# A change to a kernel

A Trainium2 kernel in raw Bass. Each change is traced through the code before it is run; then its result is given, and at the end why.

## The inputs

The reference program's inputs, by name, type and shape:

~~~text
x: float32 [8, 128, 512]
itok_B_2_6: int32 [8]
L0_cond_W_gate: float32 [1376, 512]
L0_cond_W_up: float32 [1376, 512]
L0_cond_W_down: float32 [512, 1376]
L0_cond_A_gate: float32 [1, 16, 16, 512]
L0_cond_B_gate: float32 [1, 16, 1376, 16]
L0_cond_A_up: float32 [1, 16, 16, 512]
L0_cond_B_up: float32 [1, 16, 1376, 16]
L0_cond_A_down: float32 [1, 16, 16, 1376]
L0_cond_B_down: float32 [1, 16, 512, 16]
L0_ffn_ln_w: float32 [512]
L0_ffn_gate_w: float32 [1792, 512]
L0_ffn_up_w: float32 [1792, 512]
L0_ffn_down_w: float32 [512, 1792]
~~~

## The kernel

This version passes the check below. Lines that stand in the diff are not repeated here, as marked.

~~~python
from contextlib import ExitStack
import concourse.bass as bass
from concourse import mybir
TOK, H, R, RANK, B = 1024, 512, 16, 16, 8
P = 128
KT = H // P
FC, FF = 11, 14
NT = FC + FF
PAIRS = B // 2
CH = 512
PT = 2 * P
# ... lines 12 to 18 stand in the diff
    ds = bass.ds
    ctx = ExitStack()
    with ctx:
        def sb(name, shape, dt, where=ctx):
            return where.enter_context(nc.sbuf_tensor(name, shape, dt))
        def sem(name):
            return ctx.enter_context(nc.semaphore(name))
        raw_gu = sb("raw_gu", [P, 2, 2, H], f32)
        raw_d = sb("raw_d", [P, 2, H], f32)
        wgu = sb("wgu", [P, 2, 2, 2, H], f32r)
        xT = sb("xT", [P, 2, KT, TOK], f32r)
        wd = sb("wd", [P, FF * 2 * H], f32r)
        pb = sb("pb", [P, FF * 2 * PT], f32r)
        tok = sb("tok", [P, 4, H], f32)
        silu = sb("silu", [P, 2, CH], f32)
        tadd = sb("tadd", [32, 2, PT], f32)
        tsum = sb("tsum", [32, 2, PT], f32)
        mask = sb("mask", [32, 2, PT], f32)
        ident = sb("ident", [P, P], f32)
        lnw = sb("lnw", [P, KT], f32)
        stat = sb("stat", [P, 8], f32)
        idx = sb("idx", [1, B], i32)
        with ExitStack() as early:
            act_c = sb("act_c", [P, FC * TOK], f32, early)
            ad = sb("ad", [P, FC, P], f32r, early)
            ad_raw = sb("ad_raw", [P, B, FC * RANK], f32, early)
        act_f = sb("act_f", [P, FF * TOK], f32)
# ... lines 46 to 74 stand in the diff
        s_agu_ld, s_bgu_ld = sem("agu_loaded"), [sem("bgu_loaded_0"), sem("bgu_loaded_1")]
        s_ad_ld, s_bd_ld = sem("ad_loaded"), sem("bd_loaded")
        s_st_ld = [sem("stack_loaded_even"), sem("stack_loaded_odd")]
        s_hi = {n: sem(f"{n}_hi") for n in ("x", "w", "wd", "agu", "bgu", "ad", "bd", "act", "nx", "t")}
        s_split = {n: sem(f"{n}_split") for n in ("x", "w", "wd", "agu", "bgu", "ad", "bd", "act", "nx")}
        s_gate, s_up = sem("gate_ready"), sem("up_ready")
        s_silu, s_act = sem("silu_done"), sem("act_done")
        s_t, s_tadd, s_tsum, s_tmask, s_tsplit = (sem(n) for n in (
            "t_ready", "tadd_done", "tsum_done", "tmask_done", "t_split"))
        s_pb_used = sem("act_pair_used")
        s_y = sem("y_ready")
        s_ss, s_var, s_std, s_inv = (sem(n) for n in ("squares_done", "var_done", "std_done", "inv_done"))
        s_newton = sem("newton_steps")
        s_y_taken = sem("y_taken")
        s_tr, s_nraw = sem("transposed"), sem("nraw_done")
        s_xr_ld, s_out = [sem("xrow_loaded_0"), sem("xrow_loaded_1")], [sem("out_stored_0"), sem("out_stored_1")]
        block = ctx.enter_context(nc.Block())
        def v32(ap):
            return ap.bitcast(f32)
        def w_loads(i, c):
            return i + (c + 1) // 2
        def wd_loads(i, c):
            return i + c // 2 + 1
        def over_tiles(eng, first, last, body):
            twos = (last - first + 1) // 2
            if twos > 1:
                with eng.Fori(0, twos) as i:
                    body(i, first)
                    body(i, first + 1)
                first += 2 * twos
            for c in range(first, last + 1):
                body(0, c)
        @block.sync
        def _(sp):
            def load_w(i, c):
                n = 2 * i + c
                if not (isinstance(n, int) and n < 2):
                    sp.wait_ge(s_split["w"], 2 * n - 2)
                sp.dma_start(raw_gu[:, c % 2, :, :], wgu_in[ds(n, 1), :, :].rearrange(
                    "o p (g f) -> (o p) g f", g=2)).then_inc(s_w_ld[c % 2], 16)
            def load_wd(i, c):
                n = 2 * i + c
                if not (isinstance(n, int) and n < 1):
                    sp.wait_ge(s_split["wd"], n)
                sp.dma_start(raw_d[:, c % 2, :], wd_in[ds(n, 1), :, :].rearrange(
                    "o p h -> (o p) h")).then_inc(s_wd_ld[c % 2], 16)
# ... lines 121 to 130 stand in the diff
                sp.dma_start(x_raw[:, k, 0:CH], xT_in[:, k, 0:CH]).then_inc(s_x_ld[0][k], 16)
            sp.dma_start(raw_gu[:, 0, 1, :], wgu_in[0, :, H:2 * H]).then_inc(s_w0_ld[1], 16)
            sp.dma_start(lnw[:, :], lnw_in[:, :]).then_inc(s_lnw, 16)
            sp.wait_ge(s_idx, 16)
            which = [sp.value_load(idx[0:1, b:b + 1], min_val=0, max_val=R - 1) for b in range(B)]
# ... lines 136 to 154 stand in the diff
            for rep in range(3):
                for b in range(B):
# ... lines 157 to 169 stand in the diff
                load_w(i, c + 1)
                load_wd(i, c)
            over_tiles(sp, FC, NT - 2, tile_d)
            load_wd(0, NT - 1)
            for t in range(2):
                sp.wait_ge(s_y_taken, 8)
                sp.dma_start(tok[:, 2 + t, :], x_in[t * P:t * P + P, :]).then_inc(s_xr_ld[t], 16)
            def store(q, t):
                sp.wait_ge(s_y_taken, 2 * q + t + 9)
                sp.dma_start(out[ds(q * PT + t * P, P), :], tok[:, 2 + t, :]).then_inc(s_out[t], 16)
            with sp.Fori(0, PAIRS - 1) as q:
                for t in range(2):
                    store(q, t)
                    sp.wait_ge(s_out[t], 16 * q + 16)
                    sp.dma_start(tok[:, 2 + t, :], x_in[ds(q * PT + PT + t * P, P), :]).then_inc(s_xr_ld[t], 16)
            for t in range(2):
                store(PAIRS - 1, t)
            for t in range(2):
                sp.wait_ge(s_out[t], 16 * PAIRS)
        @block.gpsimd
        def _(pool):
            nc.gpsimd.memset(ident[:, :], 0.0).then_inc(s_memset, 1)
            nc.gpsimd.memset(mask[:, :, :], LORA_SCALE).then_inc(s_memset, 1)
            nc.gpsimd.memset(v32(ad[:, :, :]), 0.0).then_inc(s_const, 1)
            pool.wait_ge(s_memset, 2)
            nc.gpsimd.affine_select(out=ident[:, :], in_=ident[:, :], compare_op=ALU.not_equal, fill=1.0,
                                    base=0, pattern=[[-1, P]], channel_multiplier=1).then_inc(s_const, 1)
            nc.gpsimd.affine_select(out=mask[:, :, 0:P], in_=mask[:, :, 0:P], compare_op=ALU.is_ge, fill=0.0,
                                    base=RANK - 1, pattern=[[0, 2], [0, P]], channel_multiplier=-1
                                    ).then_inc(s_const, 1)
            nc.gpsimd.affine_select(out=mask[:, :, P:PT], in_=mask[:, :, P:PT], compare_op=ALU.is_ge, fill=0.0,
                                    base=-RANK, pattern=[[0, 2], [0, P]], channel_multiplier=1
                                    ).then_inc(s_const, 1)
        @block.scalar
        def _(a):
            def hi(name, out, raw):
# ... lines 206 to 212 stand in the diff
                if not (isinstance(i, int) and c < 2):
                    a.wait_ge(s_up, 4 * i + 2 * c - 2)
                for g in range(2):
                    hi("w", wgu[:, c % 2, g, 0, :], raw_gu[:, c % 2, g, :])
            def hi_wd(i, c, base):
                a.wait_ge(s_wd_ld[c % 2], 16 * wd_loads(i, c))
                hi("wd", wd[:, ds((2 * i + c - base) * 2 * H, H)], raw_d[:, c % 2, :])
            def do_silu(i, c, chunk):
                n = 2 * i + c
                a.wait_ge(s_gate, 2 * n + chunk + 1)
                if not (isinstance(n, int) and n < 1):
                    a.wait_ge(s_act, 2 * n - 2 + chunk + 1)
                nc.scalar.activation(silu[:, chunk, :], bank[2 * chunk][:, :], ACT.Silu).then_inc(s_silu, 1)
            def t_parts(m, banks):
                a.wait_ge(s_t, m + 1)
                for j, (src, row) in enumerate(banks):
                    ins = nc.scalar.activation(tadd[:, j, :], src[row:row + 32, 0:PT], ACT.Copy)
                ins.then_inc(s_tadd, 1)
            def act_pair(q, tiles, act, before):
                for ft in tiles:
                    if before is not None and ft == FF - 1:
                        a.wait_ge(s_y, 2 * q + 8)
# ... lines 235 to 246 stand in the diff
            hi_x(0)
            a.wait_ge(s_w0_ld[1], 16)
            hi("w", wgu[:, 0, 1, 0, :], raw_gu[:, 0, 1, :])
            a.wait_ge(s_agu_ld, 16 * B)
            agu_out = agu.rearrange("p q k (s g b r) -> p q k s g b r", s=2, g=2, b=2)
            agu_in4 = agu_raw.rearrange("p (q b) g k r -> p q b g k r", b=2)
# ... lines 253 to 275 stand in the diff
                do_silu(i, c, 0)
                do_silu(i, c, 1)
            over_tiles(a, 1, FC - 2, lambda i, c: tile(i, c, 0))
            hi_w(0, FC)
# ... lines 280 to 290 stand in the diff
            a.wait_ge(s_bd_ld, 16 * 3 * B)
            a.wait_ge(s_up, 2 * FC)
            hi("bd", bd, bd_raw)
            def norm(q, t):
                m = 2 * q + t
                a.wait_ge(s_y, m + 1)
                nc.scalar.activation(silu[:, 0, :], Y_BANK[t][:, :], ACT.Square,
                                     accum_out=stat[:, 0:1]).then_inc(s_ss, 1)
                a.wait_ge(s_var, m + 1)
                nc.scalar.activation(stat[:, 2:3], stat[:, 1:2], ACT.Sqrt).then_inc(s_std, 1)
            def hi_nx(q, t):
                m = 2 * q + t
                a.wait_ge(s_nraw, m + 1)
                hi("nx", xT[:, 0, :, ds(m * P, P)], silu[:, 1, :].rearrange("p (k n) -> p k n", k=KT))
            def pair_b(q, last):
                t_parts(PAIRS + q, [(T_BANK, 64)])
# ... lines 307 to 320 stand in the diff
            pair_b(PAIRS - 1, True)
            over_tiles(a, FC, NT - 2, lambda i, c: tile(i, c, FC))
            hi_wd(0, NT - 1, FC)
            do_silu(0, NT - 1, 0)
            a.wait_ge(s_act, 2 * NT - 1)
            act_pair(0, range(FF), act_f, None)
            do_silu(0, NT - 1, 1)
            a.wait_ge(s_act, 2 * NT)
            with a.Fori(1, PAIRS) as q:
                act_pair(q, range(FF), act_f, PAIRS * FC + (q - 1) * (FF - 1))
        @block.vector
        def _(v):
            def sub(out, raw, part):
                return nc.vector.tensor_tensor(out, raw, v32(part), ALU.subtract)
            def lo(name, count, out, raw, part):
                v.wait_ge(s_hi[name], count)
                sub(out, raw, part).then_inc(s_split[name], 1)
            def lo_x(c):
                for k in range(KT):
                    cols = slice(c * CH, (c + 1) * CH)
                    lo("x", KT * c + k + 1, xT[:, 1, k, cols], x_raw[:, k, cols], xT[:, 0, k, cols])
            def lo_w(i, c, g):
                lo("w", 4 * i + 2 * c + g + 1, wgu[:, c % 2, g, 1, :], raw_gu[:, c % 2, g, :],
                   wgu[:, c % 2, g, 0, :])
            def lo_wd(i, c, base):
                n = 2 * i + c
                at = (n - base) * 2 * H
                lo("wd", n + 1, wd[:, ds(at + H, H)], raw_d[:, c % 2, :], wd[:, ds(at, H)])
            def do_act(i, c, chunk, act, base):
                n = 2 * i + c
                v.wait_ge(s_up, 2 * n + chunk + 1)
                v.wait_ge(s_silu, 2 * n + chunk + 1)
                nc.vector.tensor_tensor(act[:, ds((n - base) * TOK + chunk * CH, CH)], silu[:, chunk, :],
                                        bank[2 * chunk + 1][:, :], ALU.mult).then_inc(s_act, 1)
            def t_whole(m, banks, out):
                k = len(banks)
                v.wait_ge(s_tadd, m + 1)
                if not (isinstance(m, int) and m < 1):
                    v.wait_ge(s_tsplit, m)
                for j, (src, row) in enumerate(banks):
                    ins = nc.vector.tensor_tensor(tsum[:, j, :], src[row:row + 32, 0:PT], tadd[:, j, :], ALU.add)
                ins.then_inc(s_tsum, 1)
                v.wait_ge(s_tsum, m + 1)
                nc.vector.tensor_tensor(tsum[:, 0:k, :], tsum[:, 0:k, :], mask[:, 0:k, :], ALU.mult
                                        ).then_inc(s_tmask, 1)
                v.wait_ge(s_hi["t"], m + 1)
                whole = tsum[:, :, :] if k == 2 else tsum[:, 0, :]
                nc.vector.tensor_copy(out[32:64], v32(out[0:32]))
                sub(out[64:96], whole, out[0:32]).then_inc(s_tsplit, 1)
            def act_pair(q, tiles, act, count):
# ... lines 371 to 382 stand in the diff
            lo_w(0, 0, 1)
            agu_out = agu.rearrange("p q k (s g b r) -> p q k s g b r", s=2, g=2, b=2)
            agu_in4 = agu_raw.rearrange("p (q b) g k r -> p q b g k r", b=2)
            for g in range(2):
# ... lines 387 to 407 stand in the diff
                lo_wd(i, c, base)
                do_act(i, c, 0, act, base)
                do_act(i, c, 1, act, base)
            over_tiles(v, 1, FC - 2, lambda i, c: tile(i, c, act_c, 0))
            lo_w(0, FC, 0)
# ... lines 413 to 420 stand in the diff
            v.wait_ge(s_lnw, 16)
            def norm(q, t):
                m = 2 * q + t
                v.wait_ge(s_ss, m + 1)
                nc.vector.tensor_scalar(stat[:, 1:2], stat[:, 0:1], 1.0 / H, NORM_EPS, ALU.mult, ALU.add
                                        ).then_inc(s_var, 1)
                v.wait_ge(s_std, m + 1)
                nc.vector.reciprocal(stat[:, 3:4], stat[:, 2:3]).then_inc(s_inv, 1)
                v.wait_ge(s_inv, m + 1)
                steps = [
                    lambda: nc.vector.tensor_scalar(stat[:, 4:5], stat[:, 3:4], stat[:, 3:4], stat[:, 1:2],
                                                    ALU.mult, ALU.mult),
                    lambda: nc.vector.tensor_scalar(stat[:, 5:6], stat[:, 4:5], -0.5, 1.5, ALU.mult, ALU.add),
                    lambda: nc.vector.tensor_tensor(stat[:, 6:7], stat[:, 3:4], stat[:, 5:6], ALU.mult),
                ]
                for k, step in enumerate(steps):
                    step().then_inc(s_newton, 1)
                    v.wait_ge(s_newton, 3 * m + k + 1)
                nc.vector.tensor_scalar(tok[:, t, :], Y_BANK[t][:, :], stat[:, 6:7], None, ALU.mult
                                        ).then_inc(s_y_taken, 1)
            def lo_nx(q, t):
# ... lines 442 to 462 stand in the diff
            pair_b(PAIRS - 1, True)
            over_tiles(v, FC, NT - 2, lambda i, c: tile(i, c, act_f, FC))
            lo_wd(0, NT - 1, FC)
            do_act(0, NT - 1, 0, act_f, FC)
            act_pair(0, range(FF), act_f, PAIRS * FC)
            do_act(0, NT - 1, 1, act_f, FC)
            def add_x(q, t):
                v.wait_ge(s_xr_ld[t], 16 * q + 16)
                v.wait_ge(s_y, 2 * q + t + 9)
                nc.vector.tensor_tensor(tok[:, 2 + t, :], tok[:, 2 + t, :], Z_BANK[t][:, :], ALU.add
                                        ).then_inc(s_y_taken, 1)
            with v.Fori(0, PAIRS - 1) as q:
                add_x(q, 0)
                act_pair(q + 1, range(FF), act_f, PAIRS * FC + (q + 1) * FF)
                add_x(q, 1)
            add_x(PAIRS - 1, 0)
            add_x(PAIRS - 1, 1)
        @block.tensor
# ... lines 481 to 500 stand in the diff
            def t_gate_up(q):
                for k in range(KT):
                    for r in range(2):
                        ins = mm(bank[4 + q][:, 0:PT], agu[:, q, k, :], xT[:, r, k, q * PT:(q + 1) * PT],
                                 start=(k == 0 and r == 0), stop=(k == KT - 1 and r == 1))
                ins.then_inc(s_t, 1)
            pe.wait_ge(s_split["w"], 1)
            project(0, 0, 0, True, first=1)
            pe.wait_ge(s_split["w"], 2)
            project(0, 1, 0, True)
            pe.wait_ge(s_split["agu"], 4)
            t_gate_up(0)
            t_gate_up(1)
# ... lines 514 to 520 stand in the diff
            project(0, 1, 1, True)
# ... lines 522 to 544 stand in the diff
                    ins = mm(bank_y[:, :], pb_t[:, ft, s, t * P:(t + 1) * P], wd_t[:, ft, r, :],
                             start=(ft == 0 and s == 0 and r == 0), stop=False)
                return ins
            def lora_down(q, t):
                mm(Y_BANK[t][:, :], td[:, t * P:(t + 1) * P], bd[:, ds(q, 1), :].rearrange("p o h -> p (o h)"),
# ... lines 550 to 557 stand in the diff
                if not first:
# ... lines 559 to 576 stand in the diff
                        if first:
# ... lines 578 to 595 stand in the diff
                for t in range(2):
                    pe.wait_ge(s_y_taken, 2 * q + t + 7)
                    for ft in range(FF):
                        if t == 0:
                            pe.wait_ge(s_split["act"], PAIRS * FC + q * FF + ft + 1)
                        for s, r in PASSES:
                            ins = mm(Z_BANK[t][:, :], pb_t[:, ft, s, t * P:(t + 1) * P], wd_t[:, ft, r, :],
                                     start=(ft == 0 and s == 0 and r == 0), stop=(ft == FF - 1 and s == 1))
                        if ft == FF - 1:
                            ins.then_inc(s_y, 1)
                        elif t == 1:
                            ins.then_inc(s_pb_used, 1)
def kernel(**inputs):
    import numpy as np
    import concourse.bacc as bacc
    from concourse.bass_utils import run_bass_kernel_spmd
    def arr(name):
        return np.asarray(inputs[name])
    def pad_rows(w, rows):
        return np.concatenate([w, np.zeros((rows - w.shape[0],) + w.shape[1:], w.dtype)], 0)
    def gate_up(gate, up, tiles):
        both = np.stack([pad_rows(gate, tiles * P), pad_rows(up, tiles * P)])
        return both.reshape(2, tiles, P, KT, P).transpose(1, 4, 0, 3, 2).reshape(tiles, P, 2 * H)
    def down(w, tiles):
        return pad_rows(w.T, tiles * P).reshape(tiles, P, H)
    x = arr("x").reshape(TOK, H)
    a_gu = np.stack([arr("L0_cond_A_gate")[0], arr("L0_cond_A_up")[0]])
    b_gu = np.stack([arr("L0_cond_B_gate")[0], arr("L0_cond_B_up")[0]])
    b_gu = np.concatenate([b_gu, np.zeros((2, R, FC * P - b_gu.shape[2], RANK), b_gu.dtype)], 2)
    a_d = arr("L0_cond_A_down")[0]
    a_d = np.concatenate([a_d, np.zeros((R, RANK, FC * P - a_d.shape[2]), a_d.dtype)], 2)
    feeds = {
        "xT_in": x.T.reshape(KT, P, TOK).transpose(1, 0, 2),
        "x_in": x,
        "idx_in": arr("itok_B_2_6").reshape(1, B),
        "wgu_in": np.concatenate([gate_up(arr("L0_cond_W_gate"), arr("L0_cond_W_up"), FC),
# ... lines 632 to 638 stand in the diff
    }
    feeds = {k: np.ascontiguousarray(v) for k, v in feeds.items()}
    nc = bacc.Bacc("TRN2", target_bir_lowering=False, num_devices=1, dynamic_dma_scratch_size=1024)
    args = [nc.dram_tensor(k, v.shape, mybir.dt.from_np(v.dtype), kind="ExternalInput").ap()
            for k, v in feeds.items()]
    out = nc.dram_tensor("out", (TOK, H), mybir.dt.float32, kind="ExternalOutput").ap()
    build(nc, *args, out)
    r = run_bass_kernel_spmd(nc, [feeds], core_ids=[0])
    return r.results[0]["out"].reshape(B, P, H)
~~~

## The check

Each version is built for the chip and then run in the instruction-level simulator with its race detector on. The run must end, and the outputs must be finite and agree with the reference within bounds. A version can fail by a data race, a semaphore race, a deadlock, NaN or inf, wrong values, a read of memory that it has not written, or a refusal by the build. The simulator fills memory that was never written with NaN and refuses most reads of bytes that still belong to an earlier tile.

## Change 1, to the kernel above

~~~diff
--- before.py
+++ after.py
@@ -12,7 +12,7 @@
 KS = 96
 NORM_EPS = 1e-5
 LORA_SCALE = 0.5
-AD_CUT = 6
+B_CUT = 2 * 2 * P
 def build(nc, xT_in, x_in, idx_in, wgu_in, wd_in, agu_in, bgu_in, ad_in, bd_in, lnw_in, out):
     f32, f32r, i32 = mybir.dt.float32, mybir.dt.float32r, mybir.dt.int32
     ALU, ACT = mybir.AluOpType, mybir.ActivationFunctionType
@@ -46,29 +46,29 @@
         wd_t = wd[:, :].rearrange("p (t s h) -> p t s h", t=FF, s=2)
         pb_t = pb[:, :].rearrange("p (t s n) -> p t s n", t=FF, s=2)
         agu = wd[:, 9 * 2 * H:11 * 2 * H].rearrange("p (q k m) -> p q k m", q=PAIRS, k=KT)
-        stack = wd[0:KS, 11 * 2 * H:13 * 2 * H].rearrange("p (y q g f) -> p y q g f", y=2, q=PAIRS, g=2)
+        stack = wd[0:KS, 11 * 2 * H:13 * 2 * H].rearrange("p (y q m) -> p y q m", y=2, q=PAIRS)
         bd = wd[0:KS, 11 * 2 * H:13 * 2 * H].rearrange("p (q h) -> p q h", q=PAIRS)
         td = wd[0:KS, 13 * 2 * H:13 * 2 * H + PT]
-        bgu = pb[:, 0:4 * FC * P].rearrange("p (s g f) -> p s g f", s=2, g=2)
+        bgu = pb[:, 0:4 * FC * P].rearrange("p (s m) -> p s m", s=2)
         tgu01 = wd[0:KS, 13 * 2 * H:14 * 2 * H].rearrange("p (q g n) -> p q g n", q=2, g=2)
         tgu23 = pb[0:KS, 12 * 2 * PT:14 * 2 * PT].rearrange("p (q g n) -> p q g n", q=2, g=2)
         def tgu(q):
             return (tgu01 if q < 2 else tgu23)[:, q % 2]
         ad_hl = ad[:, :, :].rearrange("p t (s b r) -> p t s b r", s=2, b=4)
         agu_raw = act_c[:, 3 * TOK:4 * TOK].rearrange("p (b g k r) -> p b g k r", b=B, g=2, k=KT)
-        bgu_raw = act_c[:, 4 * TOK:4 * TOK + 2 * FC * P].rearrange("p (g f) -> p g f", g=2)
+        bgu_raw = act_c[:, 4 * TOK:4 * TOK + 2 * FC * P]
         x_raw = act_c[:, 7 * TOK:11 * TOK].rearrange("p (k n) -> p k n", k=KT)
         bd_raw = tok[0:KS, :, :]
         bank = [ctx.enter_context(nc.psum_tensor(f"bank{i}", [P, CH], f32)) for i in range(8)]
         T_BANK = bank[4]
-        Y_BANK = [bank[5], bank[2]]
-        TR_BANK = [bank[6], bank[7]]
+        Y_BANK = [bank[5], bank[7]]
+        TR_BANK = bank[6]
         Z_BANK = [bank[4], bank[5]]
         s_idx = sem("idx_loaded")
         s_lnw = sem("lnw_loaded")
         s_const = sem("consts_made")
         s_memset = sem("memset_done")
-        s_x_ld = [[sem(f"x_loaded_{c}{k}") for k in range(KT)] for c in range(2)]
+        s_x_ld = [[sem(f"x_loaded_{c}{k}") for k in range(KT if c == 0 else 2)] for c in range(2)]
         s_w0_ld = [sem("gate0_loaded"), sem("up0_loaded")]
         s_w_ld = [sem("w_loaded_even"), sem("w_loaded_odd")]
         s_wd_ld = [sem("wd_loaded_even"), sem("wd_loaded_odd")]
@@ -121,10 +121,9 @@
             def load_stack(i, c):
                 n = 2 * i + c
                 for rep, part in enumerate((0, 1, 0)):
-                    for q in range(PAIRS):
-                        sp.dma_start(v32(stack[32 * rep:32 * rep + 32, c % 2, q]),
-                                     v32(bgu[32 * q:32 * q + 32, part, :, ds(n * P, P)])
-                                     ).then_inc(s_st_ld[c % 2], 16)
+                    sp.dma_start(v32(stack[32 * rep:32 * rep + 32, c % 2]),
+                                 v32(bgu[:, part, ds(n * 2 * P, 2 * P)]).rearrange("(q r) m -> r q m", q=PAIRS)
+                                 ).then_inc(s_st_ld[c % 2], 16)
             sp.dma_start(idx[:, :], idx_in[:, :]).then_inc(s_idx, 16)
             sp.dma_start(raw_gu[:, 0, 0, :], wgu_in[0, :, 0:H]).then_inc(s_w0_ld[0], 16)
             for k in range(KT):
@@ -136,19 +135,25 @@
             for b in range(B):
                 sp.dma_start(agu_raw[:, b], agu_in[ds(which[b], 1)].rearrange(
                     "o p (g k r) -> (o p) g k r", g=2, k=KT)).then_inc(s_agu_ld, 16)
-            for part, (lo, hi) in enumerate(((0, 2 * P), (2 * P, FC * P))):
-                if part == 1:
-                    for k in range(KT):
-                        sp.dma_start(x_raw[:, k, CH:TOK], xT_in[:, k, CH:TOK]).then_inc(s_x_ld[1][k], 16)
-                    load_w(0, 1)
+            for k in range(0, KT, 2):
+                sp.dma_start(x_raw[:, k:k + 2, CH:TOK], xT_in[:, k:k + 2, CH:TOK]).then_inc(s_x_ld[1][k // 2], 16)
+            def load_b(part, lo, hi):
                 for b in range(B):
-                    sp.dma_start(bgu_raw[RANK * b:RANK * b + RANK, :, lo:hi],
-                                 bgu_in[ds(which[b], 1), :, :, lo:hi].rearrange("o r g f -> (o r) g f")
+                    sp.dma_start(bgu_raw[RANK * b:RANK * b + RANK, lo:hi],
+                                 bgu_in[ds(which[b], 1), :, lo:hi].rearrange("o r m -> (o r) m")
                                  ).then_inc(s_bgu_ld[part], 16)
+            load_b(0, 0, B_CUT)
+            load_w(0, 1)
             sp.wait_ge(s_split["bgu"], 1)
             load_stack(0, 0)
             load_stack(0, 1)
+            load_b(1, B_CUT, 2 * FC * P)
             load_wd(0, 0)
+            load_w(0, 2)
+            sp.wait_ge(s_split["bgu"], 2)
+            sp.wait_ge(s_up, 2)
+            load_stack(0, 2)
+            load_wd(0, 1)
             for b in range(B):
                 sp.dma_start(ad_raw[:, b, :], ad_in[ds(which[b], 1)].rearrange("o p f -> (o p) f")
                              ).then_inc(s_ad_ld, 16)
@@ -157,13 +162,12 @@
                     row = 32 * rep + RANK * (b % 2)
                     sp.dma_start(bd_raw[row:row + RANK, b // 2, :],
                                  bd_in[ds(which[b], 1)].rearrange("o r h -> (o r) h")).then_inc(s_bd_ld, 16)
-            sp.wait_ge(s_split["bgu"], 2)
             def tile_a(i, c):
                 load_w(i, c + 1)
                 load_wd(i, c)
                 sp.wait_ge(s_up, 4 * i + 2 * c)
                 load_stack(i, c + 1)
-            over_tiles(sp, 1, FC - 2, tile_a)
+            over_tiles(sp, 2, FC - 2, tile_a)
             load_w(0, FC)
             load_wd(0, FC - 1)
             def tile_d(i, c):
@@ -206,7 +210,8 @@
                 nc.scalar.activation(out, raw, ACT.Copy).then_inc(s_hi[name], 1)
             def hi_x(c):
                 for k in range(KT):
-                    a.wait_ge(s_x_ld[c][k], 16)
+                    if c == 0 or k % 2 == 0:
+                        a.wait_ge(s_x_ld[c][k // (1 + c)], 16)
                     hi("x", xT[:, 0, k, c * CH:(c + 1) * CH], x_raw[:, k, c * CH:(c + 1) * CH])
             def hi_w(i, c):
                 a.wait_ge(s_w_ld[c % 2], 16 * w_loads(i, c))
@@ -235,12 +240,10 @@
                     elif before is not None:
                         a.wait_ge(s_pb_used, before + ft + 1)
                     hi("act", pb_t[:, ft, 0, :], act[:, ds(q * PT + ft * TOK, PT)])
-            def ad_pair(q, lo, n):
+            def ad_pair(q):
                 for b in range(2):
-                    ins = nc.scalar.activation(
-                        ad_hl[:, lo:lo + n, 0, b, :],
-                        ad_raw[:, ds(2 * q + b, 1), lo * RANK:(lo + n) * RANK].rearrange(
-                            "p o (t r) -> p (o t) r", r=RANK), ACT.Copy)
+                    ins = nc.scalar.activation(ad_hl[:, :, 0, b, :], ad_raw[:, ds(2 * q + b, 1), :].rearrange(
+                        "p o (t r) -> p (o t) r", r=RANK), ACT.Copy)
                 ins.then_inc(s_hi["ad"], 1)
             a.wait_ge(s_w0_ld[0], 16)
             hi("w", wgu[:, 0, 0, 0, :], raw_gu[:, 0, 0, :])
@@ -253,23 +256,23 @@
             for g in range(2):
                 for b in range(2):
                     hi("agu", agu_out[:, :, :, 0, g, b, :], agu_in4[:, :, b, g, :, :])
+            hi_x(1)
             a.wait_ge(s_bgu_ld[0], 16 * B)
-            hi("bgu", bgu[:, 0, :, 0:2 * P], bgu_raw[:, :, 0:2 * P])
-            hi_x(1)
+            hi("bgu", bgu[:, 0, 0:B_CUT], bgu_raw[:, 0:B_CUT])
             def t_gate_up(q):
                 t_parts(q, [(bank[4 + q], 64), (bank[4 + q], 96)])
                 a.wait_ge(s_tmask, q + 1)
                 nc.scalar.activation(tgu(q)[0:32], tsum[:, :, :], ACT.Copy).then_inc(s_hi["t"], 1)
             t_gate_up(0)
             t_gate_up(1)
-            hi_w(0, 1)
-            a.wait_ge(s_bgu_ld[1], 16 * B)
-            hi("bgu", bgu[:, 0, :, 2 * P:FC * P], bgu_raw[:, :, 2 * P:FC * P])
             t_gate_up(2)
             t_gate_up(3)
-            hi_wd(0, 0, 0)
+            hi_w(0, 1)
             do_silu(0, 0, 0)
             do_silu(0, 0, 1)
+            a.wait_ge(s_bgu_ld[1], 16 * B)
+            hi("bgu", bgu[:, 0, B_CUT:], bgu_raw[:, B_CUT:])
+            hi_wd(0, 0, 0)
             def tile(i, c, base):
                 hi_w(i, c + 1)
                 hi_wd(i, c, base)
@@ -280,11 +283,10 @@
             hi_wd(0, FC - 1, 0)
             do_silu(0, FC - 1, 0)
             for y in range(2):
-                a.wait_ge(s_st_ld[y], 16 * 12 * (FC // 2 + 1 - y))
+                a.wait_ge(s_st_ld[y], 16 * 3 * (FC // 2 + 1 - y))
             a.wait_ge(s_ad_ld, 16 * B)
             a.wait_ge(s_const, 4)
-            ad_pair(0, 0, AD_CUT)
-            ad_pair(0, AD_CUT, FC - AD_CUT)
+            ad_pair(0)
             a.wait_ge(s_act, 2 * FC - 1)
             act_pair(0, range(FC), act_c, None)
             do_silu(0, FC - 1, 1)
@@ -307,14 +309,13 @@
                 a.wait_ge(s_tmask, PAIRS + q + 1)
                 nc.scalar.activation(td[0:32], tsum[:, 0, :], ACT.Copy).then_inc(s_hi["t"], 1)
                 if not last:
-                    act_pair(q + 1, range(0, AD_CUT), act_c, q * FC)
-                    ad_pair(q + 1, 0, AD_CUT)
+                    ad_pair(q + 1)
+                    act_pair(q + 1, range(0, 4), act_c, q * FC)
                 norm(q, 0)
                 if not last:
-                    act_pair(q + 1, range(AD_CUT, FC), act_c, q * FC)
-                    ad_pair(q + 1, AD_CUT, FC - AD_CUT)
+                    act_pair(q + 1, range(4, FC), act_c, q * FC)
+                norm(q, 1)
                 hi_nx(q, 0)
-                norm(q, 1)
                 hi_nx(q, 1)
             with a.Fori(0, PAIRS - 1) as q:
                 pair_b(q, False)
@@ -371,12 +372,11 @@
                 for ft in tiles:
                     lo("act", count + ft + 1, pb_t[:, ft, 1, :], act[:, ds(q * PT + ft * TOK, PT)],
                        pb_t[:, ft, 0, :])
-            def ad_pair(q, lo_t, n, count):
-                v.wait_ge(s_hi["ad"], count)
+            def ad_pair(q):
+                v.wait_ge(s_hi["ad"], q + 1)
                 for b in range(2):
-                    ins = sub(ad_hl[:, lo_t:lo_t + n, 1, b, :],
-                              ad_raw[:, ds(2 * q + b, 1), lo_t * RANK:(lo_t + n) * RANK].rearrange(
-                                  "p o (t r) -> p (o t) r", r=RANK), ad_hl[:, lo_t:lo_t + n, 0, b, :])
+                    ins = sub(ad_hl[:, :, 1, b, :], ad_raw[:, ds(2 * q + b, 1), :].rearrange(
+                        "p o (t r) -> p (o t) r", r=RANK), ad_hl[:, :, 0, b, :])
                 ins.then_inc(s_split["ad"], 1)
             lo_w(0, 0, 0)
             lo_x(0)
@@ -387,21 +387,21 @@
                 for b in range(2):
                     lo("agu", 2 * g + b + 1, agu_out[:, :, :, 1, g, b, :], agu_in4[:, :, b, g, :, :],
                        agu_out[:, :, :, 0, g, b, :])
-            lo("bgu", 1, bgu[:, 1, :, 0:2 * P], bgu_raw[:, :, 0:2 * P], bgu[:, 0, :, 0:2 * P])
             lo_x(1)
+            lo("bgu", 1, bgu[:, 1, 0:B_CUT], bgu_raw[:, 0:B_CUT], bgu[:, 0, 0:B_CUT])
             v.wait_ge(s_const, 4)
             def t_gate_up(q):
                 t_whole(q, [(bank[4 + q], 0), (bank[4 + q], 32)], tgu(q))
             t_gate_up(0)
             t_gate_up(1)
+            t_gate_up(2)
+            t_gate_up(3)
             lo_w(0, 1, 0)
             lo_w(0, 1, 1)
-            lo("bgu", 2, bgu[:, 1, :, 2 * P:FC * P], bgu_raw[:, :, 2 * P:FC * P], bgu[:, 0, :, 2 * P:FC * P])
-            t_gate_up(2)
-            t_gate_up(3)
-            lo_wd(0, 0, 0)
             do_act(0, 0, 0, act_c, 0)
             do_act(0, 0, 1, act_c, 0)
+            lo("bgu", 2, bgu[:, 1, B_CUT:], bgu_raw[:, B_CUT:], bgu[:, 0, B_CUT:])
+            lo_wd(0, 0, 0)
             def tile(i, c, act, base):
                 lo_w(i, c + 1, 0)
                 lo_w(i, c + 1, 1)
@@ -413,8 +413,7 @@
             lo_w(0, FC, 1)
             lo_wd(0, FC - 1, 0)
             do_act(0, FC - 1, 0, act_c, 0)
-            ad_pair(0, 0, AD_CUT, 1)
-            ad_pair(0, AD_CUT, FC - AD_CUT, 2)
+            ad_pair(0)
             act_pair(0, range(FC), act_c, 0)
             do_act(0, FC - 1, 1, act_c, 0)
             lo("bd", 1, bd[32:64], bd_raw[32:64], bd[32:64])
@@ -442,21 +441,20 @@
                 m = 2 * q + t
                 raw = silu[:, 1, :].rearrange("p (k n) -> p k n", k=KT)
                 v.wait_ge(s_tr, m + 1)
-                nc.vector.tensor_tensor(raw, TR_BANK[t][:, :].rearrange("p (k n) -> p k n", k=KT),
+                nc.vector.tensor_tensor(raw, TR_BANK[:, :].rearrange("p (k n) -> p k n", k=KT),
                                         lnw[:, :].unsqueeze(2).to_broadcast([P, KT, P]), ALU.mult
                                         ).then_inc(s_nraw, 1)
                 lo("nx", m + 1, xT[:, 1, :, ds(m * P, P)], raw, xT[:, 0, :, ds(m * P, P)])
             def pair_b(q, last):
                 t_whole(PAIRS + q, [(T_BANK, 0)], td)
                 if not last:
-                    act_pair(q + 1, range(0, AD_CUT), act_c, (q + 1) * FC)
-                    ad_pair(q + 1, 0, AD_CUT, 2 * q + 3)
+                    ad_pair(q + 1)
+                    act_pair(q + 1, range(0, 4), act_c, (q + 1) * FC)
                 norm(q, 0)
                 if not last:
-                    act_pair(q + 1, range(AD_CUT, FC), act_c, (q + 1) * FC)
-                    ad_pair(q + 1, AD_CUT, FC - AD_CUT, 2 * q + 4)
+                    act_pair(q + 1, range(4, FC), act_c, (q + 1) * FC)
+                norm(q, 1)
                 lo_nx(q, 0)
-                norm(q, 1)
                 lo_nx(q, 1)
             with v.Fori(0, PAIRS - 1) as q:
                 pair_b(q, False)
@@ -481,20 +479,21 @@
         def _(pe):
             mm = nc.tensor.matmul
             PASSES = ((0, 0), (0, 1), (1, 0))
-            def project(par, g, chunk, lora, first=None):
+            def project(par, g, chunk, lora, first=None, cols=(0, CH)):
+                lo, hi = cols
                 for k in range(KT):
                     if first is not None:
                         pe.wait_ge(s_split["x"], first + k)
                     for s, r in PASSES:
                         last = k == KT - 1 and s == 1 and not lora
-                        ins = mm(bank[2 * chunk + g][:, :], wgu[:, par, g, s, k * P:(k + 1) * P],
-                                 xT[:, r, k, chunk * CH:(chunk + 1) * CH],
+                        ins = mm(bank[2 * chunk + g][:, lo:hi], wgu[:, par, g, s, k * P:(k + 1) * P],
+                                 xT[:, r, k, chunk * CH + lo:chunk * CH + hi],
                                  start=(k == 0 and s == 0 and r == 0), stop=last)
                 return ins
             def lora_gu(par, g, chunk):
                 for q in (2 * chunk, 2 * chunk + 1):
                     half = (q % 2) * PT
-                    ins = mm(bank[2 * chunk + g][:, half:half + PT], stack[:, par, q, g, :], tgu(q)[:, g, :],
+                    ins = mm(bank[2 * chunk + g][:, half:half + PT], stack[:, par, q, g * P:(g + 1) * P], tgu(q)[:, g, :],
                              start=False, stop=(q % 2 == 1))
                 ins.then_inc((s_gate, s_up)[g], 1)
                 return ins
@@ -514,7 +513,7 @@
             project(0, 0, 1, True, first=KT + 1)
             t_gate_up(2)
             t_gate_up(3)
-            pe.wait_ge(s_st_ld[0], 16 * 12)
+            pe.wait_ge(s_st_ld[0], 16 * 3)
             pe.wait_ge(s_tsplit, 2)
             lora_gu(0, 0, 0)
             lora_gu(0, 1, 0)
@@ -522,23 +521,20 @@
             pe.wait_ge(s_tsplit, 4)
             lora_gu(0, 0, 1)
             lora_gu(0, 1, 1)
-            def tile(i, c, lora, between=None):
+            def tile(i, c, lora):
                 n = 2 * i + c
                 for chunk in range(2):
                     for g in range(2):
                         if chunk == 0:
                             pe.wait_ge(s_split["w"], 2 * n + g + 1)
                             if lora and g == 0:
-                                pe.wait_ge(s_st_ld[c % 2], 16 * 12 * wd_loads(i, c))
+                                pe.wait_ge(s_st_ld[c % 2], 16 * 3 * wd_loads(i, c))
                         pe.wait_ge((s_silu, s_act)[g], 2 * n - 2 + chunk + 1)
                         ins = project(c % 2, g, chunk, lora)
                         if lora:
                             ins = lora_gu(c % 2, g, chunk)
                         else:
                             ins.then_inc((s_gate, s_up)[g], 1)
-                    if between and chunk == 0:
-                        between()
-                return ins
             over_tiles(pe, 1, FC - 1, lambda i, c: tile(i, c, True))
             def down(bank_y, ft, t):
                 for s, r in ((0, 0), (0, 1), (1, 0)):
@@ -550,8 +546,10 @@
                    start=False, stop=True).then_inc(s_y, 1)
             def transposes(q, t):
                 pe.wait_ge(s_y_taken, 2 * q + t + 1)
+                if t == 1:
+                    pe.wait_ge(s_nraw, 2 * q + 1)
                 for k in range(KT):
-                    ins = nc.tensor.transpose(TR_BANK[t][:, k * P:(k + 1) * P], tok[:, t, k * P:(k + 1) * P],
+                    ins = nc.tensor.transpose(TR_BANK[:, k * P:(k + 1) * P], tok[:, t, k * P:(k + 1) * P],
                                               ident[:, :])
                 ins.then_inc(s_tr, 1)
             def pair_b(q, first):
@@ -559,18 +557,16 @@
                     pe.wait_ge(s_y_taken, 2 * q - 1)
                 for ft in range(FC):
                     pe.wait_ge(s_split["act"], q * FC + ft + 1)
-                    if ft in (0, AD_CUT):
-                        pe.wait_ge(s_split["ad"], 2 * q + 1 + (ft > 0))
+                    if ft == 0:
+                        pe.wait_ge(s_split["ad"], q + 1)
                     for r in range(2):
                         ins = mm(T_BANK[:, 0:PT], ad[:, ft, :], pb_t[:, ft, r, :],
                                  start=(ft == 0 and r == 0), stop=(ft == FC - 1 and r == 1))
                     if ft == FC - 1:
                         ins.then_inc(s_t, 1)
                     down(Y_BANK[0], ft, 0)
-                    if ft == 5 and not first:
-                        transposes(q - 1, 1)
-                if first:
-                    pe.wait_ge(s_silu, 2 * FC)
+                    if ft in (2, 7) and not first:
+                        transposes(q - 1, int(ft == 7))
                 for ft in range(FC):
                     down(Y_BANK[1], ft, 1).then_inc(s_pb_used, 1)
                     if ft == 4:
@@ -578,18 +574,23 @@
                             pe.wait_ge(s_split["bd"], 1)
                         pe.wait_ge(s_tsplit, PAIRS + q + 1)
                         lora_down(q, 0)
-                transposes(q, 0)
                 lora_down(q, 1)
             pe.wait_ge(s_split["wd"], FC)
             pe.wait_ge(s_const, 4)
             pair_b(0, True)
             with pe.Fori(1, PAIRS) as q:
                 pair_b(q, False)
-            def second_half():
-                transposes(PAIRS - 1, 1)
-                pe.wait_ge(s_split["nx"], 8)
             pe.wait_ge(s_split["nx"], 4)
-            tile(0, FC, False, second_half)
+            for g in range(2):
+                pe.wait_ge(s_split["w"], 2 * FC + g + 1)
+                project(FC % 2, g, 0, False).then_inc((s_gate, s_up)[g], 1)
+                transposes(PAIRS - 1, g)
+            pe.wait_ge(s_split["nx"], 6)
+            for g in range(2):
+                project(FC % 2, g, 1, False, cols=(0, PT))
+            pe.wait_ge(s_split["nx"], 8)
+            for g in range(2):
+                project(FC % 2, g, 1, False, cols=(PT, CH)).then_inc((s_gate, s_up)[g], 1)
             over_tiles(pe, FC + 1, NT - 1, lambda i, c: tile(i, c, False))
             pe.wait_ge(s_split["wd"], NT)
             with pe.Fori(0, PAIRS) as q:
@@ -632,7 +633,7 @@
                                   gate_up(arr("L0_ffn_gate_w"), arr("L0_ffn_up_w"), FF)], 0),
         "wd_in": np.concatenate([down(arr("L0_cond_W_down"), FC), down(arr("L0_ffn_down_w"), FF)], 0),
         "agu_in": a_gu.reshape(2, R, RANK, KT, P).transpose(1, 4, 0, 3, 2).reshape(R, P, 2 * KT * RANK),
-        "bgu_in": b_gu.transpose(1, 3, 0, 2),
+        "bgu_in": b_gu.reshape(2, R, FC, P, RANK).transpose(1, 4, 2, 0, 3).reshape(R, RANK, 2 * FC * P),
         "ad_in": a_d.reshape(R, RANK, FC, P).transpose(0, 3, 2, 1).reshape(R, P, FC * RANK),
         "bd_in": arr("L0_cond_B_down")[0].transpose(0, 2, 1),
         "lnw_in": arr("L0_ffn_ln_w").reshape(KT, P).T,
~~~

### Trace

1. Hunks in order.
   - Constants: AD_CUT goes, B_CUT = 512 comes.
   - Views: `stack` becomes [96, y, q, 256], `bgu` [128, s, 2816], `bgu_raw` flat. Y_BANK becomes banks 5 and 7, TR_BANK bank 6 alone, and `s_x_ld[1]` has two semaphores.
   - SP: `load_stack` issues 3 DMAs instead of 12. x loads come in pairs, `load_b` is new, and tile 1 of the weight loop is unrolled.
   - ACT: `hi_x` waits, one whole `ad_pair`, bgu and t_gate_up order, st_ld factor 3, `pair_b` order.
   - DVE: the same mirrored.
   - PE: `project` gains `cols`, stack slices change, transposes move, the s_silu wait goes, the first FFN tile is written out.
   - Host: `bgu_in` layout.

2. Layout. The host transposes (2,R,FC,P,RANK) by (1,4,2,0,3) to R,RANK,FC,2,P, so column n*256 + g*128 + f belongs to tile n, side g. `load_stack` takes `ds(n * 2 * P, 2 * P)`, and PE reads `stack[:, par, q, g * P:(g + 1) * P]`, [96,128]. The size is 2*4*256 = 2048 columns, equal to 2*2*H. B_CUT covers tiles 0 and 1, which are the only ones copied before the second bgu part. The layout agrees.

3. Stack counts. Tile 0 waits for 16*3. Later tiles wait for 16*3*`wd_loads(i, c)`: tile 1 gives 1, tile 2 gives 2, tile 10 gives 6. Even tiles load 6 times and odd tiles 5, matching `16 * 3 * (FC // 2 + 1 - y)`. SP loads stack 0, 1 and 2 by hand, then tile_a for 2..9 loads 3..10. Weight tiles 2, then 3..10, then FC, and wd tiles 0, 1, 2..9, 10, are all present once.

4. Does SP deadlock at the start? `load_w(0, 2)` waits for two w splits, both of tile 0. Then it waits for bgu 2 and s_up 2. PE finishes tile 0 with stack 0 and four t splits, neither needing bgu 2. ACT runs t_gate_up(0..3), hi_w(0,1) and both silus before bgu 2, and DVE has the matching order. `load_wd(0, 1)` waits for wd 1, supplied by lo_wd(0,0) after bgu 2. Overwriting stack slot 0 for tile 2 is guarded by s_up 2. No cycle.

5. x loads: for c=1, k=0 waits on semaphore 0 and k=2 on semaphore 1, each covering two slices. Both engines put x chunk 1 before bgu. The bgu_raw range ends at 4096+2816 = 6912, below x_raw at 7168. Act tile 4 is the first to overwrite bgu_raw, and DVE has finished the second bgu split by then.

6. Merged DMA legality. The source is `v32(bgu[:, part, ds(n * 2 * P, 2 * P)]).rearrange("(q r) m -> r q m", q=PAIRS)`, so dim 0 has 32 partitions and the next dim steps 32 rows, 32*7168 elements. The Trainium skill's DMA page warns that such an SBUF-side pattern builds and runs, but the chip takes the partition from dim 0 only. On silicon q=1..3 would therefore read unrelated bytes. The check here is the simulator. The SBUF page says that the access pattern's own flat indexing reads such a step as a move to another partition. Under that reading row r of pair q is partition 32q+r, exactly the former loop's `bgu[32 * q:32 * q + 32, ...]`. Which reading the simulator applies is not settled by the printed lines; this item stays open.

7. `ad_pair(q + 1)` now runs right after td. ACT overwrites ad only after `t_parts` saw s_t of pair q, incremented by the last T matmul, so PE has finished reading. Counts: ACT adds 1 per pair, DVE waits for q+1, PE for q+1. Consistent for q = 0..3.

8. Single TR bank. transposes(q-1,0) at ft 2 waits for s_y_taken 2q-1, from norm(q-1,0), which follows lo_nx(q-2,1) on DVE, itself the last reader of bank 6. transposes(q-1,1) waits for `s_nraw` 2q-1, after the t=0 read. For q=1 these are 1 and 1; for the tail, 7 and 7. Covered.

9. Could ft 7 of pair q hang? It waits for s_y_taken 2q, from norm(q-1,1). DVE reaches this after act_pair(q, 4..10), which needs pb_used (q-1)*11+11. PE issued that in pair q-1, before the lora_down(q-1,1) that norm also needs. lo_nx(q-1,0) then needs s_tr 2q-1, made at ft 2. No cycle. norm(q-1,0) needs lora_down at ft 4 of the second loop, and act_pair(0..3) asks for only four pb_used before it.

10. Bank 7 as Y_BANK[1]: in the first pair its old content, T of pair 3, was consumed before s_tsplit 4. In later pairs the wait at ft 7 covers norm(q-1,1). The removed s_silu wait guarded bank 2, which is no longer a Y bank.

11. stat and tok under the new order: norm(q,1) on ACT writes stat 0 only after s_var of t=0, and stat 2 after the next s_var, behind DVE's norm(q,0). DVE writes tok[:, t] in norm(q, t) after lo_nx(q-1,t) waited for s_tr, so the transposes have read it. silu slot 1 is rewritten after lo of t=0, which waits for hi of t=0.

12. The written-out FFN tile drops the s_silu and s_act waits. Banks 1 and 3 were last read by do_act on DVE, ahead of all lo_nx, and banks 0 and 2 by silu on ACT; each do_act waits for its silu. PE waits for nx 4, then nx 6, later increments on the strict-FIFO DVE. The columns match: chunk 0 is m 0..3, PT columns are m 4 and 5 (nx 6), the rest m 6 and 7 (nx 8). s_gate and s_up gain two each.

13. Half-bank projects: the second start clears the bits of the whole bank but, per the PSUM page, not the data. The first half's group has stopped by then, so its sums stay.

14. Weighing. Counts, banks and waits all close. The riskiest access is the source of the merged stack DMA. Nothing in the diff fills wrong bytes if that pattern is read flat; if the partition comes from dim 0 alone, pairs 1..3 get wrong LoRA factors or an out-of-range read. With the flat reading giving the former partitions exactly, a pass is the somewhat likelier forecast, held with little confidence.

Verdict before the run: it passes the check (chance of passing: 56 in 100).

### Result

The version was refused by the build.

~~~text
AssertionError: Cannot rearrange SBTensorHandle or PSumTensorHandle across different partitions
  line 646, in kernel: build(nc, *args, out)
  line 107, in build: @block.sync
  line 148, in _: load_stack(0, 0)
  line 125, in load_stack: v32(bgu[:, part, ds(n * 2 * P, 2 * P)]).rearrange("(q r) m -> r q m", q=PAIRS)
~~~

## Trying a fix

Step 6 marked this access: the build refuses "(q r) m -> r q m" on `bgu` at `load_stack(0, 0)`, since q steps 32 partitions of SBUF. A repair needs one DMA per q: 3*4 = 12 completions per stack, so all three waits must count 16*12.

~~~diff
--- before.py
+++ after.py
@@ -122,7 +122,8 @@
                 n = 2 * i + c
                 for rep, part in enumerate((0, 1, 0)):
-                    sp.dma_start(v32(stack[32 * rep:32 * rep + 32, c % 2]),
-                                 v32(bgu[:, part, ds(n * 2 * P, 2 * P)]).rearrange("(q r) m -> r q m", q=PAIRS)
-                                 ).then_inc(s_st_ld[c % 2], 16)
+                    for q in range(PAIRS):
+                        sp.dma_start(v32(stack[32 * rep:32 * rep + 32, c % 2, q]),
+                                     v32(bgu[32 * q:32 * q + 32, part, ds(n * 2 * P, 2 * P)])
+                                     ).then_inc(s_st_ld[c % 2], 16)
             sp.dma_start(idx[:, :], idx_in[:, :]).then_inc(s_idx, 16)
             sp.dma_start(raw_gu[:, 0, 0, :], wgu_in[0, :, 0:H]).then_inc(s_w0_ld[0], 16)
@@ -284,5 +285,5 @@
             do_silu(0, FC - 1, 0)
             for y in range(2):
-                a.wait_ge(s_st_ld[y], 16 * 3 * (FC // 2 + 1 - y))
+                a.wait_ge(s_st_ld[y], 16 * 12 * (FC // 2 + 1 - y))
             a.wait_ge(s_ad_ld, 16 * B)
             a.wait_ge(s_const, 4)
@@ -514,5 +515,5 @@
             t_gate_up(2)
             t_gate_up(3)
-            pe.wait_ge(s_st_ld[0], 16 * 3)
+            pe.wait_ge(s_st_ld[0], 16 * 12)
             pe.wait_ge(s_tsplit, 2)
             lora_gu(0, 0, 0)
@@ -529,5 +530,5 @@
                             pe.wait_ge(s_split["w"], 2 * n + g + 1)
                             if lora and g == 0:
-                                pe.wait_ge(s_st_ld[c % 2], 16 * 3 * wd_loads(i, c))
+                                pe.wait_ge(s_st_ld[c % 2], 16 * 12 * wd_loads(i, c))
                         pe.wait_ge((s_silu, s_act)[g], 2 * n - 2 + chunk + 1)
                         ins = project(c % 2, g, chunk, lora)
~~~

Each DMA now copies [32, 256] to [32, 256] with partitions in dim 0 only, and the flat tile layout stays. The waits total 192 per stack, 1152 for even tiles and 960 for odd ones, as issued. The remaining risk is a fault hidden by the refusal, chiefly in the new `pair_b` order, the single transpose bank or the half-bank projects; steps 8 to 13 hold on a recount, so a pass is likely. Chance of passing: 83 in 100.

The patched version failed with a data race.

~~~text
RaceCondition: Single-core race (core 0)
WRITE(silu) without proper synchronization with prior op READ(silu) which is DVE instruction #136, but this WRITE is only synchronized with DVE instructions through #135.
Prior Instruction I-1789 : DVE TensorTensor out=[dt.float32r@xT_set:R[DVE_tmp_1800][[8192, 128], [1024, 4], [1, 128]]] in=[dt.float32@silu_set+512:[[1024, 128], [1, 512]], dt.float32@xT_set:R[DVE_tmp_1794][[8192, 128], [1024, 4], [1, 128]]] op=AluOpType.subtract  update:S[nx_split]++1
Current Instruction I-1803 : DVE TensorTensor wait:S[transposed]>=R[DVE_tmp_1764] out=[dt.float32@silu_set+512:[[1024, 128], [1, 512]]] in=[dt.float32@bank6_set:[[512, 128], [1, 512]], dt.float32@lnw_set:[[4, 128], [1, 4], [0, 128]]] op=AluOpType.mult  update:S[nraw_done]++1
~~~

### A second try, on top of the first

The refusal is gone, so the first cause held; a race that it hid now shows. The message names a subtract reading `silu_set+512`, that is `silu[:, 1, :]`, and a multiply from `bank6` writing it, both on DVE. They are `lo_nx(q, 0)`'s `lo` and `lo_nx(q, 1)`'s scaling. The write waits only for `s_tr`, which PE's `transposes(q, 1)` raises after `s_nraw` of t=0; that covers DVE through #135, and the read is #136. Formerly `norm(q, 1)` stood between the two calls, and its waits on DVE results covered the read. Moving it ahead set the race off, so step 11, which counted only the `hi` wait, is wrong. The subtract already raises `s_split["nx"]`; a wait for m = 2q + 1 before the t=1 write supplies the edge. Before t=0, `norm` waits still stand.

~~~diff
--- before.py
+++ after.py
@@ -443,4 +443,6 @@
                 raw = silu[:, 1, :].rearrange("p (k n) -> p k n", k=KT)
                 v.wait_ge(s_tr, m + 1)
+                if t == 1:
+                    v.wait_ge(s_split["nx"], m)
                 nc.vector.tensor_tensor(raw, TR_BANK[:, :].rearrange("p (k n) -> p k n", k=KT),
                                         lnw[:, :].unsqueeze(2).to_broadcast([P, KT, P]), ALU.mult
~~~

When `lo_nx(q, 1)` starts, `s_split["nx"]` has been issued exactly 2q + 1 increments, the last by the subtract that reads `silu` slot 1. The wait therefore orders that read before the write and cannot deadlock, since all its increments come earlier on DVE. Its value is at least 1 for every q. What remains is a later fault in the written-out FFN tile or its half-bank sums; steps 12 and 13 hold there, so a pass is likely. Chance of passing: 84 in 100.

The patched version passed the check.

The pass confirms both patches for the check; the patched version was not run on a chip. They cure the faults: each copy keeps whole partition slices, and the wait orders the read of `silu` slot 1 before its rewrite. The merged stack copy is given up, 12 DMAs per stack again, while the flat layout and the new order stay. The first try's "steps 8 to 13 hold on a recount" is false: step 11 lacked this edge.

## Why change 1 failed

The deciding rule stands in the build's refusal: as its message puts it, an `SBTensorHandle` or `PSumTensorHandle` may not be rearranged across different partitions. The SBUF page of the Trainium skill gives the fitting principle, that an operand's partitions come from dim 0 alone. Before the change the loop over q sliced 32 partitions per copy.

The second fault has its own rule: in the check, issue order on VectorE does not show that an earlier read has completed before a later write. The writer needs a wait that implies it, or an explicit drain between the two.

On a chip. The build refuses this version, so no program exists and nothing reaches a chip.

The trace in hindsight. Step 6 reached the deciding expression and went wrong. It recalled the warning about later dims that step whole partitions, then asked only how the simulator would read the pattern. It assumed that the view could be built and never weighed a refusal, the check's first gate. Step 14 then turned the open item into a pass. Its "Counts, banks and waits all close" is also false, because the wait missing in step 11 was still missing.

The printed code pointed the other way. The other on-chip rearranges, such as `"p (q b) g k r -> p q b g k r"`, keep `p` whole and first. Merges over the first axis, such as `"o r m -> (o r) m"`, act on DRAM inputs.

Step 11 covered ScalarE's read of `silu` slot 1 by a wait, but VectorE's own read by issue order alone. The second run showed that this counts as a race, and the last run passed once `lo_nx(q, 1)` waited on `s_split["nx"]`. The question to ask when `norm(q, 1)` moved was which of its waits had been protecting the two calls around it. Steps 7 and 9 hold.

To carry over. When a change merges several partition-sliced SBUF copies into one DMA, check whether the new view splits the partition axis and moves part of it into a later dim; here the builder refuses such a rearrange, while separate partition slices passed. When a change moves work out from between two uses of one buffer, check which of its waits ordered them, even on one engine.
